# A change to a kernel

A Trainium2 kernel in raw Bass. Each change is traced through the code before it is run; then its result is given, and at the end why.

## The inputs

From the reference program:

~~~python
kernel_name = 'mk_prb_d1_jaxref_r8_b5f641'
~~~

The reference program's inputs, by name, type and shape:

~~~text
L0_attn_x: float32 [8, 512, 128]
L0_attn_adaptive_scale: float32 [16]
L0_attn_Wq: float32 [1024, 128]
L0_attn_bq: float32 [1024]
L0_attn_Wk: float32 [1024, 128]
L0_attn_bk: float32 [1024]
L0_attn_Wv: float32 [1024, 128]
L0_attn_bv: float32 [1024]
L0_attn_Wo: float32 [128, 1024]
L0_attn_bo: float32 [128]
L0_attn_gamma: float32 [128]
L0_attn_beta: float32 [128]
L0_ffn_gate_v: float32 [8, 128]
L0_ffn_gate_g: float32 [8]
L0_ffn_gate_b: float32 [8]
L0_ffn_w1_v: float32 [8, 512, 128]
L0_ffn_w1_g: float32 [8, 512]
L0_ffn_b1: float32 [8, 512]
L0_ffn_w2_v: float32 [8, 128, 512]
L0_ffn_w2_g: float32 [8, 128]
L0_ffn_b2: float32 [8, 128]
~~~

## The kernel

This version passes the check below. Parts that the changes do not touch are left out, as marked.

~~~python
from contextlib import ExitStack
import concourse.bass as bass
from concourse import mybir
F32 = mybir.dt.float32
F32R = mybir.dt.float32r
BF16 = mybir.dt.bfloat16
I32 = mybir.dt.int32
ALU = mybir.AluOpType
ACT = mybir.ActivationFunctionType
AX = mybir.AxisListType
P = 128
B, N, D = 8, 512, 128
H, HD = 16, 64
E, FH = 8, 512
QT = N // P
NPAIR = H // 2
PAIRS = B * NPAIR
UNITS = PAIRS * 2 * QT
HC = FH // P
SCALE = float(HD) ** -0.5
TILES = B * QT
BLOCKS = (2 * B * N + E * (P - 1)) // P
# ... lines 23 to 29 stand in the diff
        eng.wait_ge(sem, value)
def make_identity(nc, ctx, name):
    ident = ctx.enter_context(nc.sbuf_tensor(name, [P, P], F32))
    cleared = ctx.enter_context(nc.semaphore(name + "_cleared"))
# ... lines 34 to 41 left out
def prepare_attention(nc, a, t):
    with ExitStack() as ctx:
        def sb(name, shape, dt=F32):
            return ctx.enter_context(nc.sbuf_tensor(name, shape, dt))
        def sem(name):
            return ctx.enter_context(nc.semaphore(name))
# ... lines 48 to 51 left out
        mv = sb("mv", [P, 2, QT, 2])
        rstd = sb("rstd", [P, 2, QT])
        wo_nat = sb("wo_nat", [P, H * HD])
        bv_row = sb("bv_row", [P, H * HD])
# ... lines 56 to 62 stand in the diff
        x_loaded = [sem("x_loaded0"), sem("x_loaded1")]
        w_loaded = [sem("w_loaded0"), sem("w_loaded1")]
        x_free, w_free = sem("x_free"), sem("w_free")
        xn_free, xT_free, wT_free = sem("xn_free"), sem("xT_free"), sem("wT_free")
        chain = sem("chain")
        var_ready, std_ready = sem("var_ready"), sem("std_ready")
        xn_ready, wq_scaled = sem("xn_ready"), sem("wq_scaled")
        xn_kept, zeroed, zero_ready = [sem("xn_kept0"), sem("xn_kept1")], sem("zeroed"), sem("zero_ready")
        zeros = sb("zeros", [P, BLOCKS // 8 * P])
# ... lines 72 to 75 left out
        assert steps == NPAIR
        with nc.Block() as block:
            @block.sync
            def _(sp):
                sp.dma_start(wo_nat[:], a["Wo"]).then_inc(once, 16)
                sp.dma_start(bv_row[:], a["bv"].rearrange("(o n) -> o n", o=1).broadcast_to([P, H * HD])).then_inc(once, 16)
                sp.dma_start(out_bias[:, 0:1], a["bo"].rearrange("(p o) -> p o", o=1)).then_inc(once, 16)
                for half in range(2):
# ... lines 84 to 97 stand in the diff
                        sp.wait_ge(x_free, j + 1)
                        sp.dma_start(x_in[:, k], x_v[bass.ds(j, 1)].rearrange("o p t d -> p (o t) d")).then_inc(x_loaded[k], 16)
                        sp.wait_ge(w_free, j + 1)
                        for i, w in enumerate(("Wq", "Wk", "Wv")):
                            sp.dma_start(w_in[:, k, i], a[w][bass.ds(j * P, P), :]).then_inc(w_loaded[k], 16)
                        sp.dma_start(w_in[:, k, 3], a["Wo"][:, bass.ds(j * P, P)]).then_inc(w_loaded[k], 16)
            @block.vector
            def _(dve):
# ... lines 106 to 112 stand in the diff
                dve.wait_ge(chain, 2)
                nc.vector.tensor_tensor(out_bias[:, 2:3], out_bias[:, 0:1], out_bias[:, 1:2], ALU.add).then_inc(chain, 1)
# ... lines 115 to 121 stand in the diff
                    for k in range(2):
                        j = it * 2 + k
                        dve.wait_ge(x_loaded[k], it * 16 + 16)
                        c0 = j * (2 * QT + 1) + 7
# ... lines 126 to 140 left out
                        for q in range(QT):
                            last = nc.vector.tensor_scalar(xn[:, k, q], x_in[:, k, q], mv[:, k, q, 0:1], rstd[:, k, q:q + 1],
                                                           ALU.subtract, ALU.mult)
# ... lines 144 to 147 left out
                        nc.vector.tensor_scalar(t.yacc[:, bass.ds(j * N, N)], xT_ps[:, k], out_bias[:, 2:3], None, ALU.add)
                        nc.vector.tensor_tensor(t.xs[:, bass.ds(j * 2 * N + N, N)], xT_ps[:, k],
                                                t.xs[:, bass.ds(j * 2 * N, N)], ALU.subtract).then_inc(xT_free, 1)
                        dve.wait_ge(w_high, j + 1)
# ... lines 152 to 162 stand in the diff
            def _(pool):
                pool.memset(zeros[:], 0.0).then_inc(zero_ready, 1)
                with pool.Fori(0, steps // 2) as it:
                    for k in range(2):
                        j = it * 2 + k
                        pool.wait_ge(xn_ready, j + 1)
                        pool.tensor_copy(t.xn_rows[:, bass.ds(j * N, N)].rearrange("p (t d) -> p t d", d=P), xn[:, k])\
                            .then_inc(xn_kept[k], 1)
                pool.wait_ge(zeroed, 8 * 16)
            @block.tensor
            def _(pe):
                pe.sem_inc(w_free, 2)
                pe.sem_inc(xn_free, 2)
                with pe.Fori(0, steps // 2) as it:
                    for k in range(2):
# ... lines 178 to 187 left out
                        for i in range(4):
                            nc.tensor.transpose(wT_ps[:, k, i], w_in[:, k, i], t.ident[:]).then_inc(wT_done, 1)
# ... lines 190 to 192 left out
            def _(act):
                act.sem_inc(xT_free, 2)
                act.sem_inc(wT_free, 2)
                with act.Fori(0, steps // 2) as it:
                    for k in range(2):
                        j = it * 2 + k
                        act.wait_ge(var_ready, j + 1)
                        nc.scalar.activation(rstd[:, k], mv[:, k, :, 1], ACT.Sqrt, bias=out_bias[:, 3:4]).then_inc(std_ready, 1)
                        act.wait_ge(xT_done, j * QT + QT)
                        nc.scalar.activation(t.xs[:, bass.ds(j * 2 * N, N)], xT_ps[:, k], ACT.Copy).then_inc(x_high, 1)
# ... lines 203 to 212 stand in the diff
                                last = nc.scalar.activation(
                                    t.wo_all[half * HD:half * HD + HD, bass.ds(j * 2 * P + head * P, P)],
                                    wT_ps[head * HD:head * HD + HD, k, 3], ACT.Copy)
                        last.then_inc(w_high, 1)
def attention(nc, t):
    with ExitStack() as ctx:
        def sb(name, shape, dt=F32):
            return ctx.enter_context(nc.sbuf_tensor(name, shape, dt))
        def psum(name, shape):
            return ctx.enter_context(nc.psum_tensor(name, shape, F32))
# ... lines 223 to 238 stand in the diff
        ptl = sb("ptl", [P, 2, QT, N], F32R)
        o_sb = sb("o_sb", [P, 2, N])
        nmax = sb("nmax", [P, 8])
        rsum = sb("rsum", [P, 8])
        rinv = sb("rinv", [P, 8])
        s_ps = psum("s_ps", [P, 2, N])
        t_ps = psum("t_ps", [P, 2, N])
        o_ps = psum("o_ps", [P, 2, N])
        qo_ps = psum("qo_ps", [P, N])
        kv_ps = psum("kv_ps", [P, N])
        st_loaded = [sem("st_loaded0"), sem("st_loaded1")]
        v_loaded = sem("v_loaded")
        wo_loaded = [sem("wo_loaded0"), sem("wo_loaded1")]
        rows_loaded, picked_up, picked_stored = ([sem(f"{n}{i}") for i in range(2)]
# ... lines 253 to 259 stand in the diff
        def valid(it, unit):
# ... lines 261 to 270 stand in the diff
                return None
            kind, head, ahead = found
            pair = l // 8 + ahead
# ... lines 274 to 279 stand in the diff
            return dst[:, :, :, 0:HD], dst[:, :, :, HD:P], kv_ps[:].rearrange("p (c g n) -> p c g n", c=2, g=4)
        def pe_slot(pe, it, l):
# ... lines 282 to 294 stand in the diff
                for kc in range(QT):
                    last = nc.tensor.transpose(t_ps[:, l % 2, kc * P:kc * P + P], probs[:, l % 4, kc * P:kc * P + P],
                                               t.ident[:])
                last.then_inc(t_done, 1)
            if valid(it, l - 4):
                g, kc = l // 4 - 1, l % 4
                if kc == 0:
                    pe.wait_ge(pl_done, it * 32 + 4 * g + 4)
                    below(pe, o_done, it * 8 + g - 1)
                    if g % 4 == 0:
                        pe.wait_ge(v_low, it * 4 + g // 2 + 2)
                for part, pt in enumerate((pth, ptl)):
                    last = nc.tensor.matmul(o_ps[:, g % 2], v_sb[:, g % 8, kc], pt[:, g % 2, kc],
                                            start=kc + part == 0, stop=kc + part == QT)
                if kc == 3:
                    last.then_inc(pv_done, 1)
            found = task(it, l, PE_TASKS)
            if found:
                kind, head, pr, pi = found
                st = pr % 2
                w = w_st[:, st]
                if kind in "qk":
# ... lines 317 to 340 stand in the diff
                        out = kv_ps[:, c * 2 * P:(c + 1) * 2 * P]
                        k0 = (half * 2 + c) * P
                        xhk, xlk = xv_st[:, k0:k0 + P], xv_st[:, N + k0:N + k0 + P]
                        nc.tensor.matmul(out, xhk, wv_st[:, 0:2 * P], start=True, stop=False)
                        nc.tensor.matmul(out, xhk, wv_st[:, 2 * P:4 * P], start=False, stop=False)
                        last = nc.tensor.matmul(out, xlk, wv_st[:, 0:2 * P], start=False, stop=True)
                    last.then_inc(v_mm, 1)
                else:
                    pe.wait_ge(o_done, pi * 2 + head + 1)
# ... lines 350 to 356 stand in the diff
                                     start=head == 0, stop=head == 1).then_inc(wo_mm, 1)
        def act_slot(act, it, l):
            u = it * 32 + l
            if l % 4 == 0 and valid(it, l - 8):
# ... lines 361 to 363 left out
                below(act, wo_mm, gi - 1)
                nc.scalar.activation(o_sb[:, g % 2], o_ps[:, g % 2], ACT.Copy).then_inc(o_done, 1)
            if valid(it, l + 2):
                act.wait_ge(max_done, u + 3)
                below(act, t_done, u - 1)
                m = (l + 2) % 8
                nc.scalar.activation(probs[:, (l + 2) % 4], s_ps[:, l % 2], ACT.Exp, bias=nmax[:, m:m + 1],
                                     accum_out=rsum[:, m:m + 1]).then_inc(exp_done, 1)
            if valid(it, l):
                g, qt = l // 4, l % 4
                act.wait_ge(t_done, u + 1)
                if qt == 0:
                    below(act, pv_done, it * 8 + g - 1)
                nc.scalar.activation(pth[:, g % 2, :, qt * P:qt * P + P],
                                     t_ps[:, l % 2].rearrange("p (c q) -> p c q", c=QT), ACT.Copy).then_inc(ph_done, 1)
            found = task(it, l, ACT_TASKS)
            if found:
# ... lines 381 to 396 stand in the diff
                    if pr % 2 == 1:
                        below(act, pv_done, pi * 2 - 2)
                    nc.scalar.activation(high, values, ACT.Copy).then_inc(v_high, 1)
        def dve_slot(dve, it, l):
# ... lines 401 to 404 left out
                nc.vector.reciprocal(rinv[:, m:m + 1], rsum[:, m:m + 1]).then_inc(inv_done, 1)
            found = task(it, l, DVE_TASKS)
            if found:
# ... lines 408 to 421 stand in the diff
                    nc.vector.tensor_tensor(low, values, high, ALU.subtract).then_inc(v_low, 1)
                else:
                    dve.wait_ge(wo_mm, pi * 2 + 2)
                    below(dve, y_added, pi)
                    acc = t.yacc[:, bass.ds(pi // NPAIR * N, N)]
                    nc.vector.tensor_tensor(acc, qo_ps[:], acc, ALU.add).then_inc(y_added, 1)
            if valid(it, l + 3):
                dve.wait_ge(s_done, u + 4)
                m = (l + 3) % 8
                nc.vector.tensor_reduce(nmax[:, m:m + 1], s_ps[:, (l + 3) % 2], axis=AX.X, op=ALU.max, negate=True)\
                    .then_inc(max_done, 1)
            if valid(it, l):
                g, qt = l // 4, l % 4
                dve.wait_ge(ph_done, u + 1)
                sl = slice(qt * P, qt * P + P)
                nc.vector.tensor_tensor(ptl[:, g % 2, :, sl], t_ps[:, l % 2].rearrange("p (c q) -> p c q", c=QT),
                                        pth[:, g % 2, :, sl], ALU.subtract).then_inc(pl_done, 1)
        def pool_slot(pool, it, l):
            u = it * 32 + l
            fetch = l % 8 == 4 and pair_ok(it, l // 8)
            if fetch:
                st, i = l // 8 % 2, it * 2 + l // 8 // 2
                pool.wait_ge(rows_loaded[st], i * 16 + 16)
                below(pool, picked_stored[st], i * 16)
            if valid(it, l + 1):
                pool.wait_ge(inv_done, u + 2)
                m, pb = (l + 1) % 8, probs[:, (l + 1) % 4]
                nc.gpsimd.tensor_tensor(pb, pb, rinv[:, m:m + 1].broadcast_to([P, N]), ALU.mult).then_inc(norm_done, 1)
# ... lines 450 to 461 stand in the diff
            with eng.Fori(1, PAIRS // 4 - 1) as it:
                for l in range(32):
                    slot(eng, it, l)
            for l in range(32, 32 + 32 + 12):
                slot(eng, PAIRS // 4 - 2, l)
        with nc.Block() as block:
            @block.sync
# ... lines 469 to 476 stand in the diff
                    sp.dma_start(b_st[:, st], t.bias_all[:, bass.ds(pi % NPAIR, 1), :].rearrange("p o c -> p (o c)"))\
                        .then_inc(st_loaded[st], 16)
                def stage_values(it, m):
                    pairs = it * 2 + m
                    below(sp, v_mm, pairs * 2)
# ... lines 482 to 487 stand in the diff
                    sp.dma_start(wo_st[:, st], t.wo_all[:, bass.ds(pi % NPAIR * (2 * P), 2 * P)]).then_inc(wo_loaded[st], 16)
                def fetch_rows(it, pr):
                    i = it * 2 + pr // 2
                    below(sp, picked_up[pr % 2], i * 16)
# ... lines 492 to 496 left out
                def pair_ahead(it, pr):
                    stage_wo(it, pr)
                    if pair_ok(it, pr + 2):
# ... lines 500 to 505 stand in the diff
                stage_values(0, 0)
# ... lines 507 to 512 stand in the diff
                    for pr in range(4):
                        pair_ahead(it, pr)
                for pr in range(4):
# ... lines 516 to 530 left out
def finish(nc, a, t, out):
    with ExitStack() as ctx:
        def sb(name, shape, dt=F32):
            return ctx.enter_context(nc.sbuf_tensor("fin_" + name, shape, dt))
        def sem(name):
            return ctx.enter_context(nc.semaphore("fin_" + name))
        x_in = sb("x_in", [P, 2, QT, P])
        yb = sb("yb", [P, 2, N])
# ... lines 539 to 543 left out
        picked = sb("picked", [P, 2, 2, N])
# ... lines 545 to 547 left out
        once, eps_set, experts_added = sem("once"), sem("eps_set"), sem("experts_added")
        x_loaded = [sem("x_loaded0"), sem("x_loaded1")]
        y_copied, yT_done = sem("y_copied"), sem("yT_done")
        chain, var_ready, std_ready, block_done = sem("chain"), sem("var_ready"), sem("std_ready"), sem("block_done")
        x_v = a["x"].rearrange("b (t p) d -> b p t d", p=P)
        out_v = out.rearrange("b (t p) d -> b p t d", p=P)
        with nc.Block() as block:
            @block.sync
            def _(sp):
                for dst, src in ((gamma, "gamma"), (beta, "beta")):
                    sp.dma_start(dst[:], a[src].rearrange("(o n) -> o n", o=1).broadcast_to([P, P])).then_inc(once, 16)
# ... lines 559 to 570 left out
            def _(act):
                act.wait_ge(eps_set, 1)
                with act.Fori(0, B // 2) as it:
                    for k in range(2):
                        j = it * 2 + k
                        act.wait_ge(block_done, j + 1)
                        nc.scalar.activation(yb[:, k], t.yacc[:, bass.ds(j * N, N)], ACT.Copy).then_inc(y_copied, 1)
                        act.wait_ge(var_ready, j + 1)
                        nc.scalar.activation(rstd[:, k], mv[:, k, :, 1], ACT.Sqrt, bias=eps[:]).then_inc(std_ready, 1)
# ... lines 580 to 591 left out
            def _(dve):
# ... lines 593 to 596 left out
                dve.wait_ge(once, 32)
                with dve.Fori(0, B // 2) as it:
                    for k in range(2):
# ... lines 600 to 606 left out
                        nc.vector.tensor_tensor(x_in[:, k], x_in[:, k], beta[:].unsqueeze(1).broadcast_to([P, QT, P]), ALU.add)\
# ... lines 608 to 615 left out
                        for q in range(QT):
                            last = nc.vector.tensor_scalar(yn[:, k, q], yT_ps[:, k, q], mv[:, k, q, 0:1], rstd[:, k, q:q + 1],
                                                           ALU.subtract, ALU.mult)
                        last.then_inc(chain, 1)
                        dve.wait_ge(chain, c0 + 2 * QT + 3)
                        nc.vector.tensor_tensor(yn[:, k], yn[:, k], gamma[:].unsqueeze(1).broadcast_to([P, QT, P]), ALU.mult)\
                            .then_inc(chain, 1)
                        dve.wait_ge(chain, c0 + 2 * QT + 4)
                        nc.vector.tensor_tensor(yn[:, k], yn[:, k], x_in[:, k], ALU.add).then_inc(chain, 1)
# ... lines 625 to 627 left out
                        nc.vector.tensor_tensor(out_sb[:, k].rearrange("p t d -> p (t d)"), picked[:, k, 0],
                                                yn[:, k].rearrange("p t d -> p (t d)"), ALU.add).then_inc(block_done, 1)
            @block.gpsimd
            def _(pool):
                with pool.Fori(0, B // 2) as it:
                    for k in range(2):
                        pool.wait_ge(x_loaded[k], it * 48 + 48)
                        nc.gpsimd.tensor_tensor(picked[:, k, 0], picked[:, k, 0], picked[:, k, 1], ALU.add)\
                            .then_inc(experts_added, 1)
def route(nc, a, t):
    with ExitStack() as ctx:
        def sb(name, shape, dt=F32):
            return ctx.enter_context(nc.sbuf_tensor("rt_" + name, shape, dt))
        def sem(name):
            return ctx.enter_context(nc.semaphore("rt_" + name))
# ... lines 643 to 645 left out
        lgT = sb("lgT", [E, B, N])
# ... lines 647 to 649 left out
        before = sb("before", [P, E, E])
# ... lines 651 to 666 left out
        cleared, once, made = sem("cleared"), sem("once"), sem("made")
        chain, sq_ready, std_ready, gate_ready = sem("chain"), sem("sq_ready"), sem("std_ready"), sem("gate_ready")
        gateT_done, lgT_done, lgT_ready, lg_done = sem("gateT_done"), sem("lgT_done"), sem("lgT_ready"), sem("lg_done")
        chosen_ready, counted = sem("chosen_ready"), sem("counted")
        with nc.Block() as block:
            @block.sync
            def _(sp):
                sp.wait_ge(cleared, 1)
                sp.dma_start(gate_in[0:E, :], a["gate_v"]).then_inc(once, 16)
                sp.dma_start(gate_s[:, 1:2], a["gate_g"].rearrange("(p o) -> p o", o=1)).then_inc(once, 16)
                sp.dma_start(gate_s[:, 2:3], a["gate_b"].rearrange("(p o) -> p o", o=1)).then_inc(once, 16)
# ... lines 678 to 690 left out
            def _(act):
                act.wait_ge(sq_ready, 1)
                nc.scalar.activation(gate_s[:, 0:1], gate_s[:, 3:4], ACT.Sqrt).then_inc(std_ready, 1)
                for j in range(B):
                    act.wait_ge(lgT_done, j + 1)
                    nc.scalar.activation(lgT[:, j], g_ps[0:E, j % 2], ACT.Identity, bias=gate_s[:, 2:3]).then_inc(lgT_ready, 1)
            @block.tensor
            def _(pe):
# ... lines 699 to 701 left out
                for j in range(B):
                    xh, xl = (t.xs[:, (2 * j + i) * N:(2 * j + i + 1) * N] for i in range(2))
                    below(pe, lgT_ready, j - 1)
                    nc.tensor.matmul(g_ps[:, j % 2], gateT_h[:], xh, start=True, stop=False)
                    nc.tensor.matmul(g_ps[:, j % 2], gateT_h[:], xl, start=False, stop=False)
                    nc.tensor.matmul(g_ps[:, j % 2], gateT_l[:], xh, start=False, stop=True).then_inc(lgT_done, 1)
# ... lines 708 to 717 left out
            def _(dve):
# ... lines 719 to 725 left out
                dve.wait_ge(once, 16 * 3)
# ... lines 727 to 735 left out
                nc.vector.tensor_tensor(gateT_l[:], r_ps[:], gateT_h[:], ALU.subtract).then_inc(gate_ready, 1)
# ... lines 737 to 742 left out
                tt(lg[:], lg[:], lmax[:].unsqueeze(2).broadcast_to(by_expert), ALU.subtract)
                link(nc.vector.tensor_scalar(lg[:], lg[:], -104.0, None, ALU.max))
                shape = [P, TILES, E, E]
                li, lj = lg[:].unsqueeze(3).broadcast_to(shape), lg[:].unsqueeze(2).broadcast_to(shape)
                tt(cmp_a[:], lj, li, ALU.is_equal)
                tt(cmp_a[:], cmp_a[:], before[:].unsqueeze(1).broadcast_to(shape), ALU.mult)
                tt(cmp_b[:], lj, li, ALU.is_gt)
                tt(cmp_a[:], cmp_a[:], cmp_b[:], ALU.add)
# ... lines 751 to 755 left out
                src, step = 0, 1
                while step < TILES:
                    dst = 1 - src
                    nc.vector.tensor_copy(count[:, dst, :, 0:step], count[:, src, :, 0:step])
                    tt(count[:, dst, :, step:TILES], count[:, src, :, step:TILES], count[:, src, :, 0:TILES - step], ALU.add)
                    src, step = dst, 2 * step
                taken = over[:].rearrange("p b e -> p (b e)")[:, 0:E * TILES].rearrange("p (e s) -> p e s", s=TILES)
                tt(taken, count[:, src, :, TILES - 1:TILES].broadcast_to([P, E, TILES]),
                   steps128[:, 0:TILES].unsqueeze(1).broadcast_to([P, E, TILES]), ALU.is_gt)
                link(nc.vector.reduce_sum(blocks[:, 0], taken, axis=AX.X))
                bsrc, step = 0, 1
                while step < E:
                    bdst = 1 if bsrc != 1 else 2
                    nc.vector.tensor_copy(blocks[:, bdst, 0:step], blocks[:, bsrc, 0:step])
                    tt(blocks[:, bdst, step:E], blocks[:, bsrc, step:E], blocks[:, bsrc, 0:E - step], ALU.add)
                    bsrc, step = bdst, 2 * step
                link(nc.vector.tensor_scalar(blocks[:, bsrc], blocks[:, bsrc], float(P), None, ALU.mult))
                tt(over[:], steps128[:].unsqueeze(2).broadcast_to([P, BLOCKS, E]),
                   blocks[:, bsrc].unsqueeze(1).broadcast_to([P, BLOCKS, E]), ALU.is_ge)
# ... lines 775 to 778 left out
                tt(blocks[:, bsrc], blocks[:, bsrc], blocks[:, 0], ALU.subtract)
                tt(row[:], c_ps[:, 0, 0:TILES * E].rearrange("p (t e) -> p t e", e=E),
                   count[:, src].rearrange("p e t -> p t e"), ALU.add)
# ... lines 782 to 790 left out
def prepare_experts(nc, a, t):
    R_G1, R_G2, ROWS = 0, E * HC, E * HC + E
    with ExitStack() as ctx:
        def sb(name, shape, dt=F32):
            return ctx.enter_context(nc.sbuf_tensor("wex_" + name, shape, dt))
        def sem(name):
            return ctx.enter_context(nc.semaphore("wex_" + name))
        rows = sb("rows", [P, P])
# ... lines 799 to 804 left out
        wT_ps = ctx.enter_context(nc.psum_tensor("wex_wT_ps", [P, 2, 2, FH], F32))
        r_ps = ctx.enter_context(nc.psum_tensor("wex_r_ps", [P, P], F32))
        rows_zero, once, rowsT, sent = sem("rows_zero"), sem("once"), sem("rowsT"), sem("sent")
        w_loaded = [sem("w_loaded0"), sem("w_loaded1")]
        chain, sq_ready, std_ready, wn_ready = sem("chain"), sem("sq_ready"), sem("std_ready"), sem("wn_ready")
        wT_done, high, w_free = sem("wT_done"), sem("high"), sem("w_free")
        with nc.Block() as block:
            @block.sync
            def _(sp):
                sp.wait_ge(rows_zero, 1)
                sp.dma_start(rows[R_G1:R_G2, :], a["w1_g"].rearrange("e (c p) -> (e c) p", p=P)).then_inc(once, 16)
                sp.dma_start(rows[R_G2:ROWS, :], a["w2_g"]).then_inc(once, 16)
                sp.dma_start(t.b1[:], a["b1"].rearrange("(o e) n -> o (e n)", o=1).broadcast_to([P, E * FH])).then_inc(once, 16)
                sp.dma_start(t.b2[:], a["b2"].rearrange("(o e) n -> o (e n)", o=1).broadcast_to([P, E * D])).then_inc(once, 16)
# ... lines 819 to 827 left out
            def _(pool):
                pool.memset(rows[:], 0.0).then_inc(rows_zero, 1)
                for i in range(TILES):
                    for which in range(2):
                        pool.indirect_dma_start(
                            t.x_rows, bass.IndirectOffsetOnAxis(ap=t.token_rows[:, which, i:i + 1], axis=0),
# ... lines 834 to 836 left out
            def _(dve):
# ... lines 838 to 841 left out
                with dve.Fori(0, E // 2) as it:
                    for k in range(2):
# ... lines 844 to 860 left out
                        nc.vector.tensor_tensor(w_in[:, k, 0:HC], w_in[:, k, 0:HC],
                                                wscale[:, 0:HC].unsqueeze(2).broadcast_to([P, HC, P]), ALU.mult)
# ... lines 863 to 865 left out
                        w0 = e * 2 * FH
                        nc.vector.tensor_tensor(t.w1[:, bass.ds(w0 + FH, FH)], wT_ps[:, k, 0], t.w1[:, bass.ds(w0, FH)], ALU.subtract)
                        w2 = t.w2[:, bass.ds(w0, 2 * FH)].rearrange("p (c h d) -> p c h d", h=2, d=D)
                        nc.vector.tensor_tensor(w2[:, :, 1], wT_ps[:, k, 1].rearrange("p (c d) -> p c d", d=D), w2[:, :, 0],
                                                ALU.subtract).then_inc(w_free, 1)
            @block.tensor
            def _(pe):
                pe.wait_ge(once, 16 * 4)
                nc.tensor.transpose(r_ps[:], rows[:], t.ident[:]).then_inc(rowsT, 1)
                pe.sem_inc(wT_done, 2 * 2)
                with pe.Fori(0, E // 2) as it:
                    for k in range(2):
# ... lines 878 to 880 left out
                        for half in range(2):
                            for c in range(HC):
                                last = nc.tensor.transpose(wT_ps[:, k, half, c * P:c * P + P], w_in[:, k, half * HC + c], t.ident[:])
                            last.then_inc(wT_done, 1)
            @block.scalar
            def _(act):
                act.sem_inc(w_free, 2)
                with act.Fori(0, E // 2) as it:
                    for k in range(2):
# ... lines 890 to 893 left out
                        w0 = e * 2 * FH
                        nc.scalar.activation(t.w1[:, bass.ds(w0, FH)], wT_ps[:, k, 0], ACT.Copy).then_inc(high, 1)
                        w2 = t.w2[:, bass.ds(w0, 2 * FH)].rearrange("p (c h d) -> p c h d", h=2, d=D)
                        nc.scalar.activation(w2[:, :, 0], wT_ps[:, k, 1].rearrange("p (c d) -> p c d", d=D), ACT.Copy)\
                            .then_inc(high, 1)
def experts(nc, t):
    with ExitStack() as ctx:
        def sb(name, shape, dt=F32):
            return ctx.enter_context(nc.sbuf_tensor("exp_" + name, shape, dt))
        def psum(name, shape):
            return ctx.enter_context(nc.psum_tensor("exp_" + name, shape, F32))
        def sem(name):
            return ctx.enter_context(nc.semaphore("exp_" + name))
# ... lines 907 to 910 left out
        part, y_blk = sb("part", [P, D]), sb("y_blk", [P, 4, D])
# ... lines 912 to 919 left out
        def expert_of(eng, it, k):
            b = it * 4 + k
            at = t.block_expert[0:1, b:b + 1] if isinstance(b, int) else t.block_expert[0:1, bass.ds(b, 1)]
            return eng.value_load(at, min_val=0, max_val=E - 1)
        def pe_step(pe, it, k):
            b = it * 4 + k
            if ok(it, k + 2):
# ... lines 927 to 930 left out
                below(pe, x_low, b + 1)
                nc.tensor.transpose(x_ps[:, s, 0:P], x_blk[:, (k + 2) % 4], t.ident[:]).then_inc(xT_done, 1)
            if ok(it, k + 1):
                s = (k + 1) % 2
                w0 = expert_of(pe, it, k + 1) * (2 * FH)
                wh, wl = t.w1[:, bass.ds(w0, FH)], t.w1[:, bass.ds(w0 + FH, FH)]
                pe.wait_ge(x_low, b + 2)
                below(pe, biased, b)
# ... lines 939 to 941 left out
            if ok(it, k):
                s = k % 2
                pe.wait_ge(silu_done, b + 1)
                below(pe, h_low, b - 1)
# ... lines 946 to 948 left out
            if ok(it, k - 1):
                s = (k - 1) % 2
                w0 = expert_of(pe, it, k - 1) * (2 * FH)
                pe.wait_ge(h_low, b)
                below(pe, y_ready, b - 2)
                for p_, hT in enumerate((hT_h, hT_l)):
                    for c in range(HC):
                        last = nc.tensor.matmul(y_ps[:, s, 0:2 * D], hT[:, s, c], t.w2[:, bass.ds(w0 + c * 2 * D, 2 * D)],
                                                start=p_ + c == 0, stop=p_ + c == HC)
                last.then_inc(y_done, 1)
        def act_step(act, it, k):
            b = it * 4 + k
            if ok(it, k + 2):
                s = k % 2
                act.wait_ge(xT_done, b + 3)
                below(act, h_done, b + 1)
                nc.scalar.activation(xT_h[:, s], x_ps[:, s, 0:P], ACT.Copy).then_inc(x_high, 1)
# ... lines 966 to 969 left out
            if ok(it, k):
                s = k % 2
                act.wait_ge(hT_done, b + 1)
                below(act, y_done, b - 1)
                nc.scalar.activation(hT_h[:, s], t_ps[:, s].rearrange("p (c n) -> p c n", c=HC), ACT.Copy).then_inc(h_high, 1)
# ... lines 975 to 979 left out
        def dve_step(dve, it, k):
            b = it * 4 + k
            if ok(it, k + 2):
                s = k % 2
                dve.wait_ge(x_high, b + 3)
                nc.vector.tensor_tensor(xT_l[:, s], x_ps[:, s, 0:P], xT_h[:, s], ALU.subtract).then_inc(x_low, 1)
            if ok(it, k + 1):
# ... lines 987 to 989 left out
                below(dve, hT_done, b)
                nc.vector.tensor_tensor(hid[:, s], h_ps[:, s], t.b1[:, bass.ds(e * FH, FH)], ALU.add).then_inc(biased, 1)
            if ok(it, k - 1):
# ... lines 993 to 995 left out
                below(dve, y_ready, b - 1)
                nc.vector.tensor_tensor(part[:], y_ps[:, s, D:2 * D], t.b2[:, bass.ds(e * D, D)], ALU.add).then_inc(half_done, 1)
            if ok(it, k):
                s = k % 2
                dve.wait_ge(h_high, b + 1)
                nc.vector.tensor_tensor(hT_l[:, s], t_ps[:, s].rearrange("p (c n) -> p c n", c=HC), hT_h[:, s], ALU.subtract)\
                    .then_inc(h_low, 1)
            if ok(it, k - 1):
                s = (k - 1) % 2
                dve.wait_ge(half_done, b)
                if k % 2 == 1:
                    pair = (k - 1) // 2
                    below(dve, stored[pair % 2], (it + pair // 2) * 16)
                nc.vector.tensor_tensor(y_blk[:, (k - 1) % 4], y_ps[:, s, 0:D], part[:], ALU.add).then_inc(y_ready, 1)
        def rows_of(rows, pair):
            r0 = pair * 2 * P
            part = rows[r0:r0 + 2 * P, :] if isinstance(r0, int) else rows[bass.ds(r0, 2 * P), :]
            return part.rearrange("(c p) d -> p c d", p=P)
        def load(sp, it, k):
            pair = it * 2 + k
            below(sp, xT_done, pair * 2 - 2)
            sp.dma_start(x_blk[:, k % 2 * 2:k % 2 * 2 + 2], rows_of(t.x_rows, pair)).then_inc(loaded[k % 2], 16)
        def program(eng, step):
            for k in range(-2, 4):
                step(eng, 0, k)
            with eng.Fori(1, BLOCKS // 4 - 1) as it:
                for k in range(4):
                    step(eng, it, k)
            for k in range(4 + 2):
                step(eng, BLOCKS // 4 - 1, k)
# ... lines 1026 to 1044 left out
def build(nc, a, out):
# ... lines 1046 to 1048 left out
    t.x_rows = nc.dram_tensor("x_rows", [BLOCKS * P, D], F32).ap()
    t.y_rows = nc.dram_tensor("y_rows", [BLOCKS * P, D], F32).ap()
    t.picked = nc.dram_tensor("picked", [2, B * N, D], F32).ap()
    with ExitStack() as ctx:
        def sb(name, shape, dt=F32):
            return ctx.enter_context(nc.sbuf_tensor(name, shape, dt))
        t.xs = sb("xs", [P, B * 2 * N], F32R)
        t.yacc = sb("yacc", [P, B * N])
        t.token_rows = sb("token_rows", [P, 2, TILES], I32)
        t.ident = make_identity(nc, ctx, "ident")
        with ExitStack() as inner:
            def sbi(name, shape, dt=F32):
# ... lines 1061 to 1067 stand in the diff
                t.block_expert = sbd("block_expert", [P, BLOCKS], I32)
                t.xn_rows = sbd("xn_rows", [P, TILES * D])
                prepare_attention(nc, a, t)
                route(nc, a, t)
# ... lines 1072 to 1078 left out
_ATTN = ["x", "adaptive_scale", "Wq", "bq", "Wk", "bk", "Wv", "bv", "Wo", "bo", "gamma", "beta"]
_FFN = ["gate_v", "gate_g", "gate_b", "w1_v", "w1_g", "b1", "w2_v", "w2_g", "b2"]
def kernel(**inputs):
# ... lines 1082 to 1087 left out
    for prefix, names in (("L0_attn_", _ATTN), ("L0_ffn_", _FFN)):
        for name in names:
            v = _np.ascontiguousarray(inputs[prefix + name])
            arrays[f"in_{name}"] = v
            args[name] = nc.dram_tensor(f"in_{name}", v.shape, _mybir.dt.from_np(v.dtype), kind="ExternalInput").ap()
    out = nc.dram_tensor("out_0", (B, N, D), F32, kind="ExternalOutput").ap()
# ... lines 1094 to 1096 left out
~~~

## The check

Each version is built for the chip and then run in the instruction-level simulator with its race detector on. The run must end, and the outputs must be finite and agree with the reference within bounds. A version can fail by a data race, a semaphore race, a deadlock, NaN or inf, wrong values, a read of memory that it has not written, or a refusal by the build. The simulator fills memory that was never written with NaN and refuses most reads of bytes that still belong to an earlier tile.

## Change 1, to the kernel above

~~~diff
--- before.py
+++ after.py
@@ -23,7 +23,7 @@
 BLOCKS += -BLOCKS % 4
 LN_EPS = 1e-5
 WN_EPS = 1e-12
-QH, QL, KH, KL, QK_COLS = 0, 128, 256, 512, 768
+QH, QL, KH, KL, QK_COLS = 0, P, 2 * P, 3 * P, 4 * P
 VH, VL, TWO_COLS = 2 * QK_COLS, 2 * QK_COLS + 2 * P, 2 * QK_COLS + 4 * P
 def below(eng, sem, value):
     if not isinstance(value, int) or value > 0:
@@ -56,7 +56,7 @@
         wo_bv = sb("wo_bv", [P, H * HD])
         out_bias = sb("out_bias", [P, 4])
         q_scale = sb("q_scale", [P, NPAIR])
-        b_in = sb("b_in", [P, 3, NPAIR])
+        b_in = sb("b_in", [P, 2, NPAIR])
         xT_ps = ctx.enter_context(nc.psum_tensor("xT_ps", [P, 2, N], F32))
         wT_ps = ctx.enter_context(nc.psum_tensor("wT_ps", [P, 2, 4, P], F32))
         once = sem("once")
@@ -84,14 +84,9 @@
                     rows = slice(half * HD, half * HD + HD)
                     sp.dma_start(q_scale[rows, :], a["adaptive_scale"].rearrange("(o r h) -> h o r", h=2, o=1)[half]
                                  .broadcast_to([HD, NPAIR]), allow_slow_non_contiguous=True).then_inc(once, 16)
-                    for head in range(2):
-                        sp.dma_start(b_in[rows, 1 + head, :], a["bk"].rearrange("(r h p) -> h p r", h=2, p=HD)[head],
-                                     allow_slow_non_contiguous=True)\
-                            .then_inc(once, 16)
-                sp.dma_start(b_in[:, 0, :], a["bq"].rearrange("(r p) -> p r", p=P), allow_slow_non_contiguous=True).then_inc(once, 16)
-                sp.wait_ge(zero_ready, 1)
-                for part in range(8):
-                    sp.dma_start(t.x_rows.rearrange("(g p r) d -> g p (r d)", g=8, p=P)[part], zeros[:]).then_inc(zeroed, 16)
+                for i, name in enumerate(("bq", "bk")):
+                    sp.dma_start(b_in[:, i, :], a[name].rearrange("(r p) -> p r", p=P), allow_slow_non_contiguous=True)\
+                        .then_inc(once, 16)
                 with sp.Fori(0, steps // 2) as it:
                     for k in range(2):
                         j = it * 2 + k
@@ -106,7 +101,7 @@
                 dve.sem_inc(x_free, 2)
                 for s in xn_kept:
                     dve.sem_inc(s, 1)
-                dve.wait_ge(once, 16 * 10)
+                dve.wait_ge(once, 16 * 7)
                 nc.vector.tensor_tensor(wo_bv[:], wo_nat[:], bv_row[:], ALU.mult).then_inc(chain, 1)
                 dve.wait_ge(chain, 1)
                 nc.vector.reduce_sum(out_bias[:, 1:2], wo_bv[:], axis=AX.X).then_inc(chain, 1)
@@ -115,7 +110,7 @@
                 nc.vector.tensor_scalar(q_scale[:], q_scale[:], SCALE, None, ALU.mult).then_inc(chain, 1)
                 dve.wait_ge(chain, 4)
                 nc.vector.tensor_tensor(t.bias_all[:, :, 0], b_in[:, 0, :], q_scale[:], ALU.mult).then_inc(chain, 1)
-                nc.vector.tensor_copy(t.bias_all[:, :, 1:3], b_in[:, 1:3, :].rearrange("p h r -> p r h")).then_inc(chain, 1)
+                nc.vector.tensor_copy(t.bias_all[:, :, 1], b_in[:, 1, :]).then_inc(chain, 1)
                 nc.vector.memset(out_bias[:, 3:4], LN_EPS).then_inc(chain, 1)
                 dve.wait_ge(chain, 7)
                 with dve.Fori(0, steps // 2) as it:
@@ -152,11 +147,8 @@
                         w0, v0 = it * TWO_COLS + k * QK_COLS, it * TWO_COLS + k * P
                         nc.vector.tensor_tensor(t.wall[:, bass.ds(w0 + QL, P)], wT_ps[:, k, 0],
                                                 t.wall[:, bass.ds(w0 + QH, P)], ALU.subtract)
-                        for head in range(2):
-                            src = wT_ps[:, k, 1, head * HD:head * HD + HD].unsqueeze(1).broadcast_to([P, 2, HD])
-                            nc.vector.tensor_tensor(
-                                t.wall[:, bass.ds(w0 + KL + head * P, P)].rearrange("p (c n) -> p c n", c=2), src,
-                                t.wall[:, bass.ds(w0 + KH + head * P, P)].rearrange("p (c n) -> p c n", c=2), ALU.subtract)
+                        nc.vector.tensor_tensor(t.wall[:, bass.ds(w0 + KL, P)], wT_ps[:, k, 1],
+                                                t.wall[:, bass.ds(w0 + KH, P)], ALU.subtract)
                         nc.vector.tensor_tensor(t.wall[:, bass.ds(v0 + VL, P)], wT_ps[:, k, 2],
                                                 t.wall[:, bass.ds(v0 + VH, P)], ALU.subtract).then_inc(wT_free, 1)
             @block.gpsimd
@@ -203,10 +195,7 @@
                         act.wait_ge(wT_done, j * 4 + 4)
                         w0, v0 = it * TWO_COLS + k * QK_COLS, it * TWO_COLS + k * P
                         nc.scalar.activation(t.wall[:, bass.ds(w0 + QH, P)], wT_ps[:, k, 0], ACT.Copy)
-                        for head in range(2):
-                            src = wT_ps[:, k, 1, head * HD:head * HD + HD].unsqueeze(1).broadcast_to([P, 2, HD])
-                            nc.scalar.activation(t.wall[:, bass.ds(w0 + KH + head * P, P)].rearrange("p (c n) -> p c n", c=2),
-                                                 src, ACT.Copy)
+                        nc.scalar.activation(t.wall[:, bass.ds(w0 + KH, P)], wT_ps[:, k, 1], ACT.Copy)
                         nc.scalar.activation(t.wall[:, bass.ds(v0 + VH, P)], wT_ps[:, k, 2], ACT.Copy)
                         for head in range(2):
                             for half in range(2):
@@ -223,16 +212,16 @@
         def sem(name):
             return ctx.enter_context(nc.semaphore(name))
         w_st = sb("w_st", [P, 2, QK_COLS], F32R)
-        b_st = sb("b_st", [P, 2, 3])
+        b_st = sb("b_st", [P, 2, 2])
         wo_st = sb("wo_st", [P, 2, 2 * P])
         row_st = sb("row_st", [P, 2, 1], I32)
         picked = sb("picked_sb", [P, 2, D])
         xv_st = sb("xv_st", [P, 2 * N], F32R)
         wv_st = sb("wv_st", [P, 4 * P], F32R)
-        k_full = sb("k_full", [P, N])
+        q_pair = sb("q_pair", [P, 2, N], F32R)
+        k_pair = sb("k_pair", [P, 2, N], F32R)
         q_sb = sb("q_sb", [P, 4, N], F32R)
-        kh_sb = sb("kh_sb", [P, 4, N], F32R)
-        kl_sb = sb("kl_sb", [P, 4, N], F32R)
+        k_sb = sb("k_sb", [P, 4, 2, N], F32R)
         v_sb = sb("v_sb", [P, 8, QT, P], F32R)
         probs = sb("probs", [P, 4, N])
         pth = sb("pth", [P, 2, QT, N], F32R)
@@ -253,7 +242,8 @@
                                                  for n in ("rows_loaded", "picked_up", "picked_stored"))
         s_done, t_done, pv_done = sem("s_done"), sem("t_done"), sem("pv_done")
         q_mm, k_mm, v_mm, wo_mm = sem("q_mm"), sem("k_mm"), sem("v_mm"), sem("wo_mm")
-        k_copied, q_high, k_high, v_high = sem("k_copied"), sem("q_high"), sem("k_high"), sem("v_high")
+        q_high, k_high, v_high = sem("q_high"), sem("k_high"), sem("v_high")
+        moved = [sem("moved0"), sem("moved1")]
         q_low, k_low, v_low, y_added = sem("q_low"), sem("k_low"), sem("v_low"), sem("y_added")
         max_done, exp_done, inv_done, norm_done = sem("max_done"), sem("exp_done"), sem("inv_done"), sem("norm_done")
         ph_done, pl_done, o_done = sem("ph_done"), sem("pl_done"), sem("o_done")
@@ -261,10 +251,9 @@
             return not isinstance(it, int) or 0 <= 32 * it + unit < UNITS
         def pair_ok(it, pair):
             return not isinstance(it, int) or 0 <= 4 * it + pair < PAIRS
-        PE_TASKS = {0: ("q", 0, 1), 1: ("k", 0, 1), 3: ("k", 1, 1), 4: ("wo", 0, -1), 5: ("wo", 1, -1), 6: ("v", 0, 1)}
-        ACT_TASKS = {1: ("q", 0, 1), 2: ("k", 0, 1), 3: ("q", 1, 1), 5: ("k", 1, 1), 7: ("v", 0, 1)}
-        DVE_TASKS = {0: ("v", 0, 0), 2: ("q", 0, 1), 3: ("k", 0, 1), 4: ("q", 1, 1), 6: ("k", 1, 1), 7: ("wo", 0, -1)}
-        POOL_TASKS = {3: ("k", 0, 1), 6: ("k", 1, 1)}
+        PE_TASKS = {3: ("v", 0, 1), 4: ("wo", 0, -1), 5: ("wo", 1, -1), 6: ("k", 0, 2), 7: ("q", 0, 2)}
+        ACT_TASKS = {1: ("q", 0, 1), 5: ("v", 0, 1), 7: ("k", 0, 2)}
+        DVE_TASKS = {0: ("k", 0, 1), 2: ("q", 0, 1), 5: ("v", 0, 1), 6: ("wo", 0, -1)}
         def task(it, l, tasks):
             found = tasks.get(l % 8)
             if not found:
@@ -274,6 +263,9 @@
             if not pair_ok(it, pair + 1 if kind == "v" else pair):
                 return None
             return kind, head, pair, it * 4 + pair
+        def wait_moved(eng, it, pr):
+            if pair_ok(it, pr):
+                eng.wait_ge(moved[pr % 2], (it * 2 + pr // 2 + 1) * (8 * 16))
         def value_half(pr):
             half, first = (pr + 1) % 2, (pr + 1) // 2 % 2 * 4
             dst = v_sb[:, first:first + 4, half * 2:half * 2 + 2].rearrange("p g c n -> p c g n")
@@ -282,13 +274,12 @@
             u = it * 32 + l
             if valid(it, l + 3):
                 g, qt, bank = (l + 3) // 4, (l + 3) % 4, (l + 3) % 2
-                if qt == 0:
-                    pe.wait_ge(q_low, it * 8 + g + 1)
-                    pe.wait_ge(k_low, it * 8 + g + 1)
+                if qt == 0 and g % 2 == 0:
+                    wait_moved(pe, it, g // 2)
                 below(pe, exp_done, u + 2)
                 lhs = q_sb[:, g % 4, qt * P:qt * P + P]
-                nc.tensor.matmul(s_ps[:, bank], lhs, kh_sb[:, g % 4], start=True, stop=False)
-                nc.tensor.matmul(s_ps[:, bank], lhs, kl_sb[:, g % 4], start=False, stop=True).then_inc(s_done, 1)
+                nc.tensor.matmul(s_ps[:, bank], lhs, k_sb[:, g % 4, 0], start=True, stop=False)
+                nc.tensor.matmul(s_ps[:, bank], lhs, k_sb[:, g % 4, 1], start=False, stop=True).then_inc(s_done, 1)
             if valid(it, l):
                 below(pe, norm_done, u + 1)
                 below(pe, pl_done, u - 1)
@@ -317,24 +308,19 @@
                     x0 = pi // NPAIR * (2 * N)
                     xh, xl = t.xs[:, bass.ds(x0, N)], t.xs[:, bass.ds(x0 + N, N)]
                 if kind == "q":
-                    pe.wait_ge(st_loaded[st], (it * 2 + pr // 2 + 1) * 32)
                     below(pe, y_added, pi - 2)
                     nc.tensor.matmul(qo_ps[:], w[:, QH:QH + P], xh, start=True, stop=False)
                     nc.tensor.matmul(qo_ps[:], w[:, QH:QH + P], xl, start=False, stop=False)
                     nc.tensor.matmul(qo_ps[:], w[:, QL:QL + P], xh, start=False, stop=True).then_inc(q_mm, 1)
                 elif kind == "k":
-                    if head == 0:
-                        below(pe, v_low, pi + 1)
-                    else:
-                        pe.wait_ge(k_copied, pi * 2 + 1)
-                    hi = w[:, KH + head * P:KH + head * P + P]
-                    nc.tensor.matmul(kv_ps[:], hi, xh, start=True, stop=False)
-                    nc.tensor.matmul(kv_ps[:], hi, xl, start=False, stop=False)
-                    nc.tensor.matmul(kv_ps[:], w[:, KL + head * P:KL + head * P + P], xh, start=False, stop=True)\
-                        .then_inc(k_mm, 1)
+                    pe.wait_ge(st_loaded[st], (it * 2 + pr // 2 + 1) * 32)
+                    below(pe, v_low, pi + 1)
+                    nc.tensor.matmul(kv_ps[:], w[:, KH:KH + P], xh, start=True, stop=False)
+                    nc.tensor.matmul(kv_ps[:], w[:, KH:KH + P], xl, start=False, stop=False)
+                    nc.tensor.matmul(kv_ps[:], w[:, KL:KL + P], xh, start=False, stop=True).then_inc(k_mm, 1)
                 elif kind == "v":
                     half, pairs = (pr + 1) % 2, (pr + 1) // 2
-                    below(pe, k_copied, pi * 2 + 2)
+                    below(pe, k_low, pi + 1)
                     if half == 0:
                         pe.wait_ge(v_loaded, (it * 2 + pairs + 1) * 32)
                     for c in range(2):
@@ -350,7 +336,7 @@
                     if head == 0:
                         pe.wait_ge(wo_loaded[st], (it * 2 + pr // 2 + 1) * 16)
                         if pair_ok(it, pr + 2):
-                            pe.wait_ge(q_low, pi * 2 + 6)
+                            pe.wait_ge(q_low, pi + 3)
                         else:
                             pe.wait_ge(y_added, pi)
                     nc.tensor.matmul(qo_ps[:], wo_st[:, st, head * P:head * P + P], o_sb[:, head],
@@ -381,16 +367,13 @@
                 kind, head, pr, pi = found
                 st = pr % 2
                 if kind == "q":
-                    rows = slice(head * HD, head * HD + HD)
                     act.wait_ge(q_mm, pi + 1)
-                    below(act, s_done, pi * 8 - 8)
-                    nc.scalar.activation(q_sb[rows, st * 2 + head], qo_ps[rows], ACT.Identity, bias=b_st[rows, st, 0:1])\
-                        .then_inc(q_high, 1)
+                    wait_moved(act, it, pr - 1)
+                    nc.scalar.activation(q_pair[:, 0], qo_ps[:], ACT.Identity, bias=b_st[:, st, 0:1]).then_inc(q_high, 1)
                 elif kind == "k":
-                    act.wait_ge(k_mm, pi * 2 + head + 1)
-                    below(act, k_low, pi * 2 + head)
-                    nc.scalar.activation(k_full[:], kv_ps[:], ACT.Identity, bias=b_st[:, st, 1 + head:2 + head])\
-                        .then_inc(k_copied, 1)
+                    act.wait_ge(k_mm, pi + 1)
+                    wait_moved(act, it, pr - 1)
+                    nc.scalar.activation(k_pair[:, 0], kv_ps[:], ACT.Identity, bias=b_st[:, st, 1:2]).then_inc(k_high, 1)
                 else:
                     high, _, values = value_half(pr)
                     act.wait_ge(v_mm, pi + 2)
@@ -408,14 +391,13 @@
                 kind, head, pr, pi = found
                 st = pr % 2
                 if kind == "q":
-                    rows, other = slice(head * HD, head * HD + HD), slice(HD - head * HD, P - head * HD)
-                    dve.wait_ge(q_high, pi * 2 + head + 1)
-                    nc.vector.scalar_tensor_tensor(q_sb[other, st * 2 + head], qo_ps[rows], b_st[rows, st, 0:1],
-                                                   q_sb[rows, st * 2 + head], ALU.add, ALU.subtract).then_inc(q_low, 1)
+                    dve.wait_ge(q_high, pi + 1)
+                    nc.vector.scalar_tensor_tensor(q_pair[:, 1], qo_ps[:], b_st[:, st, 0:1], q_pair[:, 0], ALU.add, ALU.subtract)\
+                        .then_inc(q_low, 1)
                 elif kind == "k":
-                    dve.wait_ge(k_copied, pi * 2 + head + 1)
-                    below(dve, s_done, pi * 8 - 8)
-                    nc.vector.tensor_copy(kh_sb[:, st * 2 + head], k_full[:]).then_inc(k_high, 1)
+                    dve.wait_ge(k_high, pi + 1)
+                    nc.vector.scalar_tensor_tensor(k_pair[:, 1], kv_ps[:], b_st[:, st, 1:2], k_pair[:, 0], ALU.add, ALU.subtract)\
+                        .then_inc(k_low, 1)
                 elif kind == "v":
                     high, low, values = value_half(pr)
                     dve.wait_ge(v_high, pi + 2)
@@ -450,12 +432,6 @@
             if fetch:
                 pool.indirect_dma_start(picked[:, st], None, t.y_rows, bass.IndirectOffsetOnAxis(ap=row_st[:, st], axis=0))\
                     .then_inc(picked_up[st], 16)
-            found = task(it, l, POOL_TASKS)
-            if found:
-                kind, head, pr, pi = found
-                pool.wait_ge(k_high, pi * 2 + head + 1)
-                nc.gpsimd.tensor_tensor(kl_sb[:, pr % 2 * 2 + head], k_full[:], kh_sb[:, pr % 2 * 2 + head], ALU.subtract)\
-                    .then_inc(k_low, 1)
         def engine_program(eng, slot):
             for l in range(-16, 32):
                 slot(eng, 0, l)
@@ -469,8 +445,8 @@
             def _(sp):
                 def stage(it, pr):
                     st, pi = pr % 2, it * 4 + pr
-                    below(sp, k_copied, pi * 2 - 2)
-                    below(sp, q_low, pi * 2 - 2)
+                    below(sp, k_low, pi - 1)
+                    below(sp, q_low, pi - 1)
                     w0 = pi % NPAIR // 2 * TWO_COLS + pi % 2 * QK_COLS
                     sp.dma_start(w_st[:, st].bitcast(F32), t.wall[:, bass.ds(w0, QK_COLS)].bitcast(F32))\
                         .then_inc(st_loaded[st], 16)
@@ -482,6 +458,19 @@
                     x0, v0 = pairs // (NPAIR // 2) * (2 * N), pairs % (NPAIR // 2) * TWO_COLS + VH
                     sp.dma_start(xv_st[:].bitcast(F32), t.xs[:, bass.ds(x0, 2 * N)].bitcast(F32)).then_inc(v_loaded, 16)
                     sp.dma_start(wv_st[:].bitcast(F32), t.wall[:, bass.ds(v0, 4 * P)].bitcast(F32)).then_inc(v_loaded, 16)
+                def move(it, pr):
+                    st, pi = pr % 2, it * 4 + pr
+                    below(sp, s_done, pi * 8 - 8)
+                    sp.wait_ge(k_low, pi + 1)
+                    for head in range(2):
+                        for half in range(2):
+                            sp.dma_start(k_sb[half * HD:half * HD + HD, st * 2 + head].bitcast(F32),
+                                         k_pair[head * HD:head * HD + HD].bitcast(F32)).then_inc(moved[st], 16)
+                    sp.wait_ge(q_low, pi + 1)
+                    for head in range(2):
+                        for part in range(2):
+                            sp.dma_start(q_sb[part * HD:part * HD + HD, st * 2 + head].bitcast(F32),
+                                         q_pair[head * HD:head * HD + HD, part].bitcast(F32)).then_inc(moved[st], 16)
                 def stage_wo(it, pr):
                     st, pi = pr % 2, it * 4 + pr
                     below(sp, wo_mm, pi * 2 - 2)
@@ -500,6 +489,8 @@
                         stage(it, pr + 2)
                         if pr % 2 == 0:
                             stage_values(it, pr // 2 + 1)
+                    if pair_ok(it, pr + 1):
+                        move(it, pr + 1)
                     store_rows(it, pr)
                     if pair_ok(it, pr + 2):
                         fetch_rows(it, pr + 2)
@@ -507,6 +498,7 @@
                 for pr in range(2):
                     stage(0, pr)
                     fetch_rows(0, pr)
+                move(0, 0)
                 for pr in range(4):
                     pair_ahead(0, pr)
                 with sp.Fori(1, PAIRS // 4 - 1) as it:
@@ -1061,7 +1053,7 @@
                 return inner.enter_context(nc.sbuf_tensor(name, shape, dt))
             t.wall = sbi("wall", [P, NPAIR // 2 * TWO_COLS], F32R)
             t.wo_all = sbi("wo_all", [P, NPAIR * 2 * P])
-            t.bias_all = sbi("bias_all", [P, NPAIR, 3])
+            t.bias_all = sbi("bias_all", [P, NPAIR, 2])
             with ExitStack() as deeper:
                 def sbd(name, shape, dt=F32):
                     return deeper.enter_context(nc.sbuf_tensor(name, shape, dt))
~~~

### Trace

1. Hunks in order.
 - Column constants: `QH, QL, KH, KL, QK_COLS` become 0, 128, 256, 384, 512.
 - `b_in` goes from 3 to 2 planes.
 - Sync block of `prepare_attention`: four `bk` loads and one `bq` load become one each. The lines `sp.wait_ge(zero_ready, 1)` and the eight DMAs `zeros[:]` → `t.x_rows` with `.then_inc(zeroed, 16)` go away.
 - Vector: `once` wait 160 → 112, the bias copy, and the K low split into `t.wall`.
 - Scalar: the K high copy into `t.wall`.
 - `attention` buffers: `b_st` goes from 3 to 2 columns; `q_pair`, `k_pair`, `k_sb` replace `k_full`, `kh_sb`, `kl_sb`. Semaphores: `k_copied` out, `moved[2]` in.
 - Task tables; `wait_moved`; score matmuls; q/k/v tasks on PE (`qo_ps`, `kv_ps`), ACT and DVE; Pool task removed.
 - Sync: `stage` waits, new `move`, its calls. `bias_all` goes to 2 columns.

2. Constants. `TWO_COLS` = 1024 + 512 = 1536. For pair parity k, QH..KL lie at k*512 + 0..511. VH = 1024 and VL = 1280, each 256 wide with v0 offset k*128. Regions 0-1023, 1024-1279 and 1280-1535 do not overlap. `w_st` holds 512 columns and `stage` copies `QK_COLS` = 512. The layout agrees.

3. `once` count. Increments are `wo_nat`, `bv_row`, `bo` (3), `q_scale` for two halves (2), and `bq`, `bk` (2), so 7*16 = 112. The wait is `16 * 7`. `b_in[:, 0:2]` is fully written before it is read. The `bias_all` copy keeps its single increment, so `chain` still reaches 7.

4. The removed zeroing block: which waits hung on it? The increments of `zeroed` were 8 DMAs * 16 = 128. The Pool program in the same block is printed and is not altered by any hunk: it does `pool.memset(zeros[:], 0.0).then_inc(zero_ready, 1)`, runs the Fori with `xn_kept`, then `pool.wait_ge(zeroed, 8 * 16)`. That wait asks for 128.

5. Who increments `zeroed` after the change? The sync program is printed in full: three loads, the `half` loop, the new `bq`/`bk` loop, then the Fori with `x_loaded` and `w_loaded`. None names `zeroed`. The Pool program is printed in full and does not either. Some vector and tensor lines are left out, but the old total of 8*16 equals the wait exactly, and `zeros`/`zeroed` had their DMA producer only in the removed lines. `zeroed` is a local name of `prepare_attention`, so a later phase cannot raise it. It stays at 0.

6. Does Pool reach the wait? For it = 0..3, k = 0..1, `xn_ready` must reach j + 1, up to 8. The edit leaves the printed x/xn part of that chain alone: x_free starts at 2, x loads follow, and xn is normalised. The w side: `w_free` starts at 2, `wT_done` reaches j*4 + 4 from `for i in range(4)`, the ACT copies end in `w_high`, and the DVE subtractions end in `wT_free`. Replacing the two head copies by one keeps one increment on the last instruction. So the eight trips finish and Pool stops at `zeroed >= 128` with value 0. The phase's Block cannot close while Pool waits, so `route` is never completed, and the run has no way on.

7. Could the build refuse first over space? In `attention`, removed per partition: `k_full` 2048 + `kh_sb` 8192 + `kl_sb` 8192 = 18432 bytes. Added: `q_pair` 4096 + `k_pair` 4096 + `k_sb` 16384 = 24576. `w_st` falls by 2048, and `wall` from 4*2048*4 = 32768 to 4*1536*4 = 24576, so by 8192. Net 24576 - 18432 - 2048 - 8192 = -4096. Usage shrinks.

8. Operands of the new code. `scalar_tensor_tensor(q_pair[:, 1], qo_ps[:], b_st[:, st, 0:1], q_pair[:, 0], ...)` has one PSUM tensor input, one SBUF tensor and a [P,1] scalar, all starting at partition 0. The Trainium skill (PSUM page) allows one PSUM tensor input on VectorE, so it is legal. The `move` DMAs are [64, 2, 512] to [64, 2, 512] for K and [64, 512] to [64, 512] for Q, SBUF to SBUF, with no cast because both sides are bitcast to F32.

9. `moved` arithmetic. `move` issues 4 + 4 DMAs at 16 each = 128 per pair, on `moved[st]`. `wait_moved` asks (it*2 + pr//2 + 1)*128: pair 0 → 128, pair 2 → 256 on `moved[0]`. These are full totals, and the next move on the same slot waits `s_done >= pi*8 - 8`, which needs the scores of the previous same-slot pair, themselves behind `wait_moved`. Two moves are never mixed in one count.

10. Ordering at the start of attention. PE k for pair 0 at l = -10 and q at l = -9; ACT k at -9, q at -7; DVE k at -8, q at -6; `move(0, 0)` waits `k_low` 1 and `q_low` 1; PE's scores at l = -3 wait on it. No cycle appears. Does the q matmul of pair 1 at l = -1 overwrite `qo_ps` under DVE's read? The `moved` wait at l = -3 stands behind `q_low >= 1`, which closes it. Middle: `wo` of pair 0 at l = 12 waits `q_low >= 3`, and q of pair 2 was issued at l = 7. For K, `below(pe, v_low, pi + 1)` and v's `below(pe, k_low, pi + 1)` alternate `kv_ps`. At the end, `pair_ok` false selects `y_added, pi`.

11. Reuse of `q_pair` and `k_pair`: ACT writes `[:, 0]` for pair pr after `wait_moved(act, it, pr - 1)`, and DVE's write of `[:, 1]` follows ACT's increment. The DMA reads are therefore complete before either overwrite.

12. Values in padding rows of `x_rows`: with the zeroing gone, rows that no scatter fills would hold NaN when `experts` loads whole blocks. That is a second consequence, but it lies beyond the stuck wait and is not reached.

13. Ranking. The unsatisfied `pool.wait_ge(zeroed, 8 * 16)` is certain on every schedule and sits in the first phase, before the new attention code and before unwritten `x_rows` could be read. The q/k rewrite showed no fault in the printed lines. The forecast is that Pool never gets past this wait and the run or build reports a deadlock.

Verdict before the run: it deadlocks (chance of passing: 3 in 100).

### Result

The version deadlocked.

~~~text
DeadlockException: Deadlock detected!
simulate(): machine quiescent with 5 timeline(s) still parked — deadlock:
  The program has branches, so an instruction said to be still to come may never run.
  Core 0: PL is stuck at I-611 (UnconditionalBranch, just after kernel.py:161): zeroed (Sem118) is 0 and must be >= 128. Nothing found on this core adds to it.
  Core 0: PE is stuck at I-617 (EventSemaphore, just before kernel.py:692): barrier_Pool_Activation_PE_DVE_SP_release (Sem97) is 0 and must be >= 1. PL I-624 (EventSemaphore, just before kernel.py:672) would add 4, but comes 3 instructions after I-611, where PL is stuck; 5 more instructions would add to it.
  Core 0: ACT is stuck at I-615 (EventSemaphore, just before kernel.py:685): barrier_Pool_Activation_PE_DVE_SP_release (Sem97) is 0 and must be >= 1. PL I-624 (EventSemaphore, just before kernel.py:672) would add 4, but comes 3 instructions after I-611, where PL is stuck; 5 more instructions would add to it.
  Core 0: SP is stuck at I-621 (EventSemaphore, just before kernel.py:667): barrier_Pool_Activation_PE_DVE_SP_release (Sem97) is 0 and must be >= 1. PL I-624 (EventSemaphore, just before kernel.py:672) would add 4, but comes 3 instructions after I-611, where PL is stuck; 5 more instructions would add to it.
  Core 0: DVE is stuck at I-619 (EventSemaphore, just before kernel.py:717): barrier_Pool_Activation_PE_DVE_SP_release (Sem97) is 0 and must be >= 1. PL I-624 (EventSemaphore, just before kernel.py:672) would add 4, but comes 3 instructions after I-611, where PL is stuck; 5 more instructions would add to it.
~~~

## Trying a fix

Steps 4 and 5 of the trace found this fault. The message's PL at I-611 is Pool at `pool.wait_ge(zeroed, 8 * 16)`, with Sem118 at 0 against 128; the four other engines wait on Sem97 for the block's barrier. The repair supplies eight increments of 16 and the zeroed rows of step 12.

~~~diff
--- before.py
+++ after.py
@@ -88,4 +88,7 @@
                     sp.dma_start(b_in[:, i, :], a[name].rearrange("(r p) -> p r", p=P), allow_slow_non_contiguous=True)\
                         .then_inc(once, 16)
+                sp.wait_ge(zero_ready, 1)
+                for part in range(8):
+                    sp.dma_start(t.x_rows.rearrange("(g p r) d -> g p (r d)", g=8, p=P)[part], zeros[:]).then_inc(zeroed, 16)
                 with sp.Fori(0, steps // 2) as it:
                     for k in range(2):
~~~

Eight DMAs raise `zeroed` to 128 after `zero_ready` shows that `zeros` is written, so Pool leaves its block and `x_rows` has zeros in its padding. The count on `once` stays 112, and no buffer grows. The risk is a second fault in the rewritten attention, which has not run yet: the `moved` totals, the shared `kv_ps` and `qo_ps`, and the slot order. Their recount shows no cycle or missing wait, which favours a pass. Chance of passing: 88 in 100.

The patched version passed the check.

The run confirms that the first fault is gone and that the query and key rewrite passes in the simulator; the patched version was not run on a chip. The patch cures the fault: Pool's wait is met by writes that fill `x_rows`, not loosened. It gives up only the change's removal of the zeroing, and keeps the new layout, tasks and `move` DMAs. The printed lines show no second place to mend.

## Why change 1 failed

The deciding rule comes from the code and the message: a wait for at least a count needs increments on the same semaphore that reach it. Before the change the eight zeroing DMAs supplied exactly that total, and Pool's closing wait held the block open until the zeros had landed.

A chip would hang as well. The Trainium skill on debugging hangs names unsatisfiable semaphore waits as a usual cause of kernel-level hangs. No chip run is shown.

The trace in hindsight. The forecast of a deadlock was right. Steps 4 and 5 decided it, and they hold.

Step 7 is slightly off: "Net 24576 - 18432 - 2048 - 8192 = -4096" leaves out `b_st` (24 to 16 bytes) and `bias_all` (96 to 64 bytes). The net is -4136, and the conclusion that usage shrinks stands.

Step 6 rests partly on left-out lines for `xn_ready`; the message settles it, since PL reached the wait. The patched version keeps the new query and key code unchanged, so its pass supports steps 8 to 11 for the simulator.

Step 12's unfilled rows were never reached in a run. The code bears the step out: `x_rows` has 72 * 128 = 9216 rows for 2 * 8 * 512 = 8192 token assignments, so at least 1024 rows get no token. The patched version fills them with zeros.

To carry over. When a change deletes DMAs or other incrementing instructions, list each semaphore they raised, and look on every engine for a wait whose count the remaining increments can no longer reach.
